# A change to a kernel

A Trainium2 kernel in Tile. Each change is traced through the code before it is run; then its result is given, and at the end why.

## The inputs

From the reference program:

~~~python
kernel_name = 'mk_gnn_ffn_d2_gnn_r8_2027c5'
~~~

The reference program's inputs, by name, type and shape:

~~~text
x: float32 [1250, 512]
src: int32 [41250]
dst: int32 [41250]
L0_gnn_wc: float32 [512, 512]
L0_gnn_wn: float32 [512, 512]
L0_gnn_bias: float32 [512]
L0_ffn_ln_g: float32 [512]
L0_ffn_ln_b: float32 [512]
L0_ffn_Wq: float32 [512, 512]
L0_ffn_Wk: float32 [512, 512]
L0_ffn_Wv: float32 [512, 512]
L0_ffn_Wo: float32 [512, 512]
L0_ffn_qn_g: float32 [64]
L0_ffn_kn_g: float32 [64]
L0_ffn_gate_W: float32 [512, 8]
L0_ffn_gate_b: float32 [8]
L0_ffn_W1: float32 [8, 512, 256]
L0_ffn_b1: float32 [8, 256]
L0_ffn_W2: float32 [8, 256, 512]
L0_ffn_b2: float32 [8, 512]
L1_gnn_W_self: float32 [512, 512]
L1_gnn_W_neigh: float32 [512, 512]
L1_gnn_bias: float32 [512]
L1_gnn_gamma: float32 [512]
L1_gnn_beta: float32 [512]
L1_ffn_pos_w: float32 [512, 1, 3]
L1_ffn_pos_b: float32 [512]
L1_ffn_qkv_w: float32 [1536, 512]
L1_ffn_qkv_b: float32 [1536]
L1_ffn_wo_w: float32 [512, 512]
L1_ffn_wo_b: float32 [512]
~~~

## The kernel

This version passes the check below. Parts that the changes do not touch are left out, as marked.

~~~python
from contextlib import ExitStack
import concourse.bass as bass
import concourse.tile as tile
from concourse import bass_isa, mybir
from concourse._compat import with_exitstack
from concourse.bass import ds
from concourse.masks import make_identity
F32 = mybir.dt.float32
F16 = mybir.dt.float16
BF16 = mybir.dt.bfloat16
F32R = mybir.dt.float32r
U16 = mybir.dt.uint16
# ... lines 13 to 16 left out
N = 1250
P = 125
T = N // P
D = 512
K = D // 128
H = 8
# ... lines 23 to 26 left out
NCK = NE // P
# ... lines 28 to 31 left out
WIN = 28
BACK = 12
BANK = 50
# ... lines 35 to 40 left out
def tile_general(ctx: ExitStack, tc: tile.TileContext, a: dict, out: bass.AP):
    nc = tc.nc
    PSUM = bass.MemoryType.PSUM
    const = ctx.enter_context(tc.tile_pool(name="const", bufs=1))
    keep = ctx.enter_context(tc.tile_pool(name="keep", bufs=1))
    wpool = ctx.enter_context(tc.tile_pool(name="wpool", bufs=3))
    work = ctx.enter_context(tc.tile_pool(name="work", bufs=2))
# ... lines 48 to 70 left out
    atf_pool = tc.tile_pool(name="atf", bufs=1)
    atf = atf_pool.__enter__()
    AT = atf.tile([P, T, N], F32, name="AT")
    with (
        tc.tile_pool(name="edges", bufs=1) as ix,
        tc.tile_pool(name="onehot", bufs=4) as oh,
        tc.tile_pool(name="ps_adj", bufs=2, space=PSUM) as ps_adj,
    ):
# ... lines 79 to 111 left out
        causal = const.tile([P, P], F32, name="causal")
        nc.gpsimd.memset(causal, 0.0)
        nc.gpsimd.affine_select(
            out=causal, in_=causal, compare_op=ALU.is_ge, fill=LOWEST, base=0,
# ... lines 116 to 139 left out
        nc.vector.tensor_scalar(below, low, float(P), d_min, op0=ALU.add, op1=ALU.is_gt)
# ... lines 141 to 155 left out
        for m in range(T):
            begin = nc.values_load(limits[0:1, 0, m : m + 1], min_val=0, max_val=NCK - GC)
            end = nc.values_load(limits[0:1, 1, m : m + 1], min_val=0, max_val=NCK)
# ... lines 159 to 162 left out
            with tc.For_i(begin, end, GC) as c_any:
# ... lines 164 to 179 left out
    psum = ctx.enter_context(tc.tile_pool(name="psum", bufs=3, space=PSUM))
    def ps_mm():
        return psum.tile([128, 512], F32, tag="mm", name="ps_mm")
    def ps_tp():
        return psum.tile([128, 512], F32, tag="tp", name="ps_tp", bufs=2)
    def ps_o():
        return psum.tile([128, 512], F32, tag="o", name="ps_o", bufs=2)
    def ps_sm():
        return psum.tile([128, 512], F32, tag="sm", name="ps_sm", bufs=1)
# ... lines 189 to 199 left out
        ps = ps_tp()
# ... lines 201 to 206 left out
    with tc.tile_pool(name="g0", bufs=1) as g0:
# ... lines 208 to 217 left out
        for t in range(T):
            cnt = ps_sm()
# ... lines 220 to 225 left out
            agg = ps_o()
# ... lines 227 to 252 left out
    def attend(scores, values, finish):
        steps = [(i, h) for i in range(T) for h in range(H)]
        made = {steps[0]: scores(*steps[0])}
        for n, (i, h) in enumerate(steps):
            if n + 1 < len(steps):
                made[steps[n + 1]] = scores(*steps[n + 1])
# ... lines 259 to 263 left out
    y_pool = tc.tile_pool(name="y0", bufs=1)
    y0 = y_pool.__enter__()
    yT = y0.tile([128, K, N], F32, name="yT")
    with tc.tile_pool(name="qkv0", bufs=1) as qkv0:
# ... lines 268 to 300 left out
        with tc.tile_pool(name="att0", bufs=2) as at0:
            row_state = {}
            def scores0(i, h):
                if h == 0:
                    sums = work.tile([P, H], F32, name="sums")
                    row_state[i] = (ps_o(), sums)
                sums = row_state[i][1]
                j, b = h // 2, h % 2 * DH
                n = (i + 1) * P
                s = at0.tile([P, N], F32, name="s")
                for t0 in range(0, i + 1, 4):
                    t1 = min(t0 + 4, i + 1)
                    ps = ps_mm()
                    nc.tensor.matmul(ps[:P, : (t1 - t0) * P], qT[b : b + DH, j, span(i, i + 1)],
                                     kT[b : b + DH, j, span(t0, t1)], start=True, stop=True)
                    if t1 == i + 1:
                        if t1 - 1 > t0:
                            nc.scalar.copy(s[:, span(t0, i)], ps[:P, : (i - t0) * P])
                        nc.vector.tensor_add(s[:, span(i, i + 1)], ps[:P, span(i - t0, i - t0 + 1)], causal)
                    else:
                        nc.scalar.copy(s[:, span(t0, t1)], ps[:P, : (t1 - t0) * P])
                nm = at0.tile([P, 1], F32, name="nm")
                nc.vector.tensor_reduce(nm, s[:, :n], AX.X, ALU.max, negate=True)
                nc.scalar.activation(s[:, :n], s[:, :n], AF.Exp, bias=nm, accum_out=sums[:, h : h + 1])
                return s
            def values0(i, h, probs):
                weighted_values(row_state[i][0], h, probs, V, i + 1, at0)
            def finish0(i):
                oT = attention_out(*row_state.pop(i), i)
                ps = ps_sm()
# ... lines 331 to 335 left out
            attend(scores0, values0, finish0)
    with tc.tile_pool(name="moe", bufs=2) as moe:
        gate = moe.tile([P, T, E], F32, name="gate", bufs=1)
        for t in range(T):
            ps = ps_sm()
# ... lines 341 to 355 left out
            ps = ps_o()
            nc.tensor.matmul(ps[:P], gT, b2, start=True, stop=True)
            nc.vector.tensor_add(X[:, t, :], X[:, t, :], ps[:P])
        for e in range(E):
# ... lines 360 to 377 left out
            for t in range(T):
                ps = ps_o()
# ... lines 380 to 385 left out
    with tc.tile_pool(name="g1", bufs=1) as g1, tc.tile_pool(name="adj", bufs=2) as adj:
# ... lines 387 to 396 left out
        for t in range(T):
# ... lines 398 to 411 left out
            agg = ps_o()
# ... lines 413 to 424 left out
    with tc.tile_pool(name="qkv1", bufs=1) as qkv1:
# ... lines 426 to 428 left out
        with tc.tile_pool(name="conv", bufs=1) as conv:
# ... lines 430 to 461 left out
        with tc.tile_pool(name="att1", bufs=2) as at1:
            row_state = {}
            def scores1(i, h):
                if h == 0:
                    sums = work.tile([P, H], F32, name="sums")
                    row_state[i] = (ps_o(), sums)
# ... lines 468 to 489 left out
            def finish1(i):
                oT = attention_out(*row_state.pop(i), i)
                ps = ps_sm()
# ... lines 493 to 504 left out
def tile_usual(ctx: ExitStack, tc: tile.TileContext, a: dict, out: bass.AP):
    nc = tc.nc
    PSUM = bass.MemoryType.PSUM
    def pool(name, bufs, side="right"):
        p = tc.tile_pool(name=name, bufs=bufs, side=side, reuse_waits="tile")
        return p, p.__enter__()
    def close(*pools):
        for p in pools:
            p.__exit__(None, None, None)
# ... lines 514 to 562 left out
    g0_pool, g0 = pool("g0", 1, "left")
# ... lines 564 to 598 left out
    ident_b = const.tile([128, 128], BF16, name="ident_b")
    nc.gpsimd.tensor_copy(ident_b, ident)
    causal = const.tile([P, P], BF16, name="causal")
    nc.gpsimd.memset(causal, 0.0)
    nc.gpsimd.affine_select(
        out=causal, in_=causal, compare_op=ALU.is_ge, fill=LOWEST, base=0,
# ... lines 605 to 624 left out
    psum_pool = tc.tile_pool(name="psum", bufs=3, space=PSUM, reuse_waits="tile")
    manual = tc.manual_schedule()
    manual.__enter__()
    oh_pool, oh = pool("onehot", 3)
    g0t_pool, g0t = pool("g0t", 3)
    with (
        tc.tile_pool(name="ps_adj", bufs=4, space=PSUM) as ps_adj,
        tc.tile_pool(name="ps_g0", bufs=3, space=PSUM) as ps_g0,
    ):
        def one_hots(r):
            c = slice(r * ROUND, (r + 1) * ROUND)
            hots = []
            for name, n, wanted in (("L", 128, loc_s), ("R", WIN * T, key)):
                hot = oh.tile([P, ROUND, n], F16, name=name)
                shape = [P, ROUND, n // 2, 2]
                nc.vector.tensor_tensor(hot.rearrange("p q (j i) -> p q j i", i=2),
                                        ids[:, None, :n].rearrange("p q (j i) -> p q j i", i=2).to_broadcast(shape),
                                        wanted[:, c, None, :].to_broadcast(shape), ALU.is_equal)
                hots.append(hot)
            return hots
        def clear_banks(r):
            for b in sorted({b for q in range(ROUND) for b in touched.get(r * ROUND + q, ())} - opened):
                opened.add(b)
                banks[b] = ps_adj.tile([128, BANK * T], F32, name="bank")
                nc.scalar.copy(banks[b], zero)
        def counts(r, L, R):
            for q in range(ROUND):
                c = r * ROUND + q
                w0 = first_dst(c)
                for b in touched[c]:
                    d0, d1 = max(w0, b * BANK), min(w0 + WIN, (b + 1) * BANK)
                    nc.tensor.matmul(banks[b][:, (d0 - b * BANK) * T : (d1 - b * BANK) * T], L[:, q, :],
                                     R[:, q, (d0 - w0) * T : (d1 - w0) * T], start=False, stop=(c == final[b]),
                                     skip_group_check=True)
        def keep_counts(r):
            for b in sorted(banks):
                if final[b] < (r + 1) * ROUND:
                    got = banks.pop(b)[:P].rearrange("p (d s) -> p s d", s=T)
                    nc.scalar.copy(CT[:, :, b * BANK : (b + 1) * BANK], got)
        def node_stats(t):
            mv, rs = stats(g0t, X[:, t, :])
            hs[t] = (mv, rs)
        def node_norm(t):
            mv, rs = hs[t]
            hs[t] = g0t.tile([P, D], F32, name="h0", bufs=2)
            nc.vector.tensor_scalar(hs[t], X[:, t, :], mv[:, 0:1], rs, op0=ALU.subtract, op1=ALU.mult)
        def node_turn(t):
            ps = ps_g0.tile([128, 512], F32, tag="tp", name="ps_tp0", bufs=1)
            h = hs.pop(t)
            for k in range(K):
                nc.tensor.transpose(ps[:, k * P : (k + 1) * P], h[:, k * 128 : (k + 1) * 128], ident[:P, :P])
            hTs[t] = g0t.tile([128, K, P], F32, name="hT0")
            nc.scalar.copy(hTs[t], ps[:, : K * P].rearrange("p (k n) -> p k n", k=K))
        def node_product(t, w):
            ps = ps_g0.tile([128, 512], F32, tag="mm", name="ps_mm0")
            for k in range(K):
                nc.tensor.matmul(ps[:P], hTs[t][:, k, :], w[:, k, :], start=(k == 0), stop=(k == K - 1))
            return ps[:P]
        def node_near(t):
            ps = node_product(t, w_n)
            late.append(lambda: split(nb_hi[:, t, :], nb_lo[:, t, :], ps))
        def node_own(t):
            ps = node_product(t, w_c)
            late.append(lambda: nc.vector.tensor_add(X[:, t, :], X[:, t, :], ps))
        steps0 = (node_stats, node_norm, node_turn, node_near, node_own)
        order = sorted((1.0 + 2.85 * t + (0.0, 1.0, 1.5, 2.5, 3.8)[i], i, t) for t in range(T) for i in range(5))
        late, banks, touched, hs, hTs = [], {}, {}, {}, {}
        for c in range(NCK):
            for b in range(N // BANK):
                if max(first_dst(c), b * BANK) < min(first_dst(c) + WIN, (b + 1) * BANK):
                    touched.setdefault(c, []).append(b)
        final = {b: max(c for c in touched if b in touched[c]) for b in range(N // BANK)}
        rounds = NCK // ROUND
        opened = set()
        clear_banks(0)
        made = {0: one_hots(0), 1: one_hots(1)}
        for r in range(rounds):
            if r + 2 < rounds:
                made[r + 2] = one_hots(r + 2)
            while late:
                late.pop(0)()
            clear_banks(r + 1)
            counts(r, *made.pop(r))
            keep_counts(r)
            while order and (order[0][0] <= r or r == rounds - 1):
                _, i, t = order.pop(0)
                steps0[i](t)
        while late:
# ... lines 713 to 726 stand in the diff
            nc.tensor.transpose(ps[:, k * P : (k + 1) * P], x[:, k * 128 : (k + 1) * 128], ident[:P, :P])
        return ps[:, : K * P].rearrange("p (k n) -> p k n", k=K)
    def product(ps, xT, t, w):
        for k in range(K):
            nc.tensor.matmul(ps, xT[:, k, span(t, t + 1)], w[:, k, :], start=(k == 0), stop=(k == K - 1))
    def summed(ps, ad):
        for n, (t, part) in enumerate((t, part) for t in range(T) for part in (nb_hi, nb_lo)):
            nc.tensor.matmul(ps, ad[:, t, :], part[:, t, :], start=(n == 0), stop=(n == 2 * T - 1))
    w_k = load_w(a["Wk"], "w_k")
    w_v = load_w(a["Wv"], "w_v")
    y_pool, y0 = pool("y0", 1)
    qT = yT = y0.tile([128, K, N], F32, name="yT")
    stacks_pool, stacks_p = pool("stacks", 3)
    work_pool, work = pool("work", 2)
    adj_pool, adj = pool("adj", 2)
    nc.vector.memset(deg, 0.0)
    ads, cnts, hs, hTs = {}, {}, {}, {}
    def adj_turn(t):
        if t >= T:
            return
        ads[t] = adj.tile([P, T, P], F32R, name="ad")
        for h in range(2):
            ps = ps_tp(F16)
            for d in range(5):
                nc.tensor.transpose(ps[:P, d * 128 : d * 128 + P], CT[:, t, span(5 * h + d, 5 * h + d + 1)], ident16[:P, :P])
            nc.scalar.copy(ads[t][:, 5 * h : 5 * h + 5, :],
                           ps[:P, : 5 * 128].rearrange("p (t n) -> p t n", n=128)[:, :, :P])
        junk = adj.tile([P, N], F16, name="junk", bufs=1)
        cnts[t] = adj.tile([P, 1], F32, name="cnt")
        nc.scalar.activation(junk, CT[:, t, :], AF.Identity, accum_out=cnts[t])
    def adj_sum(t):
        nc.gpsimd.tensor_add(X[:, t, :], X[:, t, :], bias0)
        rc = cnts.pop(t)
        nc.vector.tensor_scalar(rc, rc, 1.0, None, op0=ALU.max)
        nc.vector.reciprocal(rc, rc)
        part = adj.tile([P, T], F32, name="part")
        ad = ads.pop(t)
        nc.vector.tensor_reduce(part, ad.bitcast(F32), AX.X, ALU.add)
        nc.vector.tensor_add(deg, deg, part)
        agg = ps_o()
        summed(agg[:P], ad)
        nc.vector.scalar_tensor_tensor(X[:, t, :], agg[:P], rc, X[:, t, :], op0=ALU.mult, op1=ALU.add)
    def norm0(t):
        if t >= T:
            return
        hs[t] = work.tile([P, D], F32, name="h")
        norm(hs[t], X[:, t, :])
    def again0(t):
        if t >= T:
            return
        h = hs[t]
        hs[t] = work.tile([P, D], F32, name="u")
        norm(hs[t], h)
    def turn0(t):
        if t >= T:
            return
        hT = work.tile([128, K, P], F32, tag="xT4", name="hT_t")
        ps = transposed(hs.pop(t))
        for k in range(K):
            nc.scalar.activation(hT[:, k, :], ps[:, k, :], AF.Identity,
                                 bias=ln_b[:, k : k + 1], scale=ln_g[:, k : k + 1])
        hTs[t] = hT
    adj_turn(0)
    for t in range(T):
        adj_turn(t + 1)
        adj_sum(t)
        if 2 <= t < 4:
            norm0(t - 2)
# ... lines 795 to 801 stand in the diff
    V = V_all[:P].rearrange("p (t d) -> p t d", t=T)
    kn_gs = const.tile([128, 1], F32, name="kn_gs")
    nc.vector.tensor_scalar(kn_gs, kn_g, float(DH) ** 0.5, None, op0=ALU.mult)
    def project0(t, w):
        ps = ps_mm()
        product(ps[:P], hTs[t], 0, w)
        return ps
    def squares0(ps):
        sq = work.tile([P, D], F32, name="sq")
        nc.scalar.square(sq, ps[:P])
        ss = work.tile([P, H], F32, name="ss")
        nc.vector.tensor_reduce(ss, sq.rearrange("p (h d) -> p h d", h=H), AX.X, ALU.add)
        nc.vector.tensor_scalar(ss, ss, 1e-12, None, op0=ALU.add)
        nc.vector.reciprocal(ss, ss)
        return ss
    def scaled0(ps, ss):
        xn = work.tile([P, H, DH], F32, tag="heads", name="xn")
        nc.vector.tensor_mul(xn, ps[:P].rearrange("p (h d) -> p h d", h=H),
                             ss[:, :, None].to_broadcast([P, H, DH]))
        return xn
    def keep_q0(t, xn):
        nc.vector.tensor_scalar(qT[:, :, span(t, t + 1)], transposed(xn.rearrange("p h d -> p (h d)")),
                                qn_g, None, op0=ALU.mult)
    def keep_k0(t, ps):
        for a_, (own, other) in enumerate(PAIRS):
            hi, lo = (K2[r, a_::2, span(t, t + 1)] for r in (own, other))
# ... lines 828 to 834 stand in the diff
    def halves0(n):
        if not on(n):
            return
        i, j = steps[n]
        S = stacks[n] = stacks_p.tile([128, 2, 2, P], F32R, name="stacks")
        for a_, (own, other) in enumerate(PAIRS):
            hi, lo = S[own, 0, a_, :], S[own, 1, a_, :]
            q = qT[own, j, span(i, i + 1)]
            nc.scalar.copy(hi, q)
# ... lines 844 to 849 stand in the diff
        if turned_k is not None:
            keep_k0(t - 1, turned_k)
        if t == T - 1:
            for n in range(3):
                halves0(n)
        norm0(t + 2)
        q_ss = squares0(q)
        turn0(t + 1)
        nc.scalar.sqrt(q_ss, q_ss)
        k = project0(t, w_k)
        qn = scaled0(q, q_ss)
        again0(t + 2)
# ... lines 862 to 867 stand in the diff
        turned_k = transposed(kn.rearrange("p h d -> p (h d)"))
        hTs.pop(t)
    keep_k0(T - 1, turned_k)
    nc.vector.tensor_reduce(edges, deg, AX.X, ALU.add)
    nc.vector.tensor_scalar(deg, deg, 1.0, None, op0=ALU.max)
    nc.vector.reciprocal(deg, deg)
    close(work_pool)
    psum_pool.__exit__(None, None, None)
    experts = {}
    gate_pool, gate_p = pool("gate", 1)
    gate = gate_p.tile([P, T, E], F32, name="gate")
    b2 = gate_p.tile([4 * E, D], F32, name="b2")
# ... lines 880 to 917 stand in the diff
            s = score[n, a_][:, : (steps[n][0] + 1) * P]
            nm = at0.tile([P, 1], F32, tag=f"nm{a_}", name="nm")
            nc.vector.tensor_reduce(nm, s, AX.X, ALU.max, negate=True)
            score[n, a_] = (s, nm)
        def weights0(n, a_):
            if not on(n):
                return
            if a_ == 0:
                sums[n] = at0.tile([P, 2], F32, name="sums0")
            s, nm = score.pop((n, a_))
            e = es[n, a_] = at0.tile([P, N], F32, tag=f"e{a_}", name="e")
            nc.scalar.activation(e[:, : (steps[n][0] + 1) * P], s, AF.Exp, bias=nm, accum_out=sums[n][:, a_ : a_ + 1])
        def sums_over0(n):
            if not on(n):
                return
            nc.vector.reciprocal(sums[n], sums[n])
            rb = at0.tile([P, 2, DH], F32, name="rb0")
            nc.gpsimd.tensor_copy(rb, sums[n][:, :, None].to_broadcast([P, 2, DH]))
            sums[n] = rb.rearrange("p h d -> p (h d)")
        def turns0(n):
            if not on(n):
                return []
            i, j = steps[n]
            pT = pTs[n] = at0.tile([P, 2, T, P], F32, name="pT")
            def turn(m, a_, t0, t1):
                ps = ps_t0.tile([128, 512], F32, tag="t", name="ps_t0")
                for t in range(t0, t1):
                    nc.tensor.transpose(ps[:P, span(t - t0, t - t0 + 1)], es[n, a_][:, span(t, t + 1)], ident[:P, :P])
                dest, got = pT[:, a_, t0:t1, :], ps[:P, : (t1 - t0) * P].rearrange("p (t n) -> p t n", n=P)
                if m in (3, 5):
                    nc.vector.tensor_copy(dest, got)
                else:
                    nc.scalar.copy(dest, got)
            blocks = [(a_, t0) for a_ in range(2) for t0 in range(0, i + 1, 4)]
            return [lambda m=m, a_=a_, t0=t0: turn(m, a_, t0, min(t0 + 4, i + 1)) for m, (a_, t0) in enumerate(blocks)]
        def values0(n, part):
            if not on(n):
                return
            i, j = steps[n]
            if part == 0:
                outs[n] = ps_o0.tile([128, 512], F32, tag="o", name="O")
                nc.tensor.transpose(outs[n][:, 256 : 256 + P], sums.pop(n), ident[:P, :P])
            for t in range((i + 1) * part // 3, (i + 1) * (part + 1) // 3):
                for a_ in range(2):
                    h = 2 * j + a_
                    nc.tensor.matmul(outs[n][a_ * DH : (a_ + 1) * DH, :P], V[:, t, h * DH : (h + 1) * DH],
                                     pTs[n][:, a_, t, :], start=(t == 0), stop=(t == i))
        def fills0(n):
            if n not in FILL:
                return []
            f, t0, t1 = FILL[n]
            w1 = experts[0][0]
            ps = shared[0][:, 1024 : 1024 + (t1 - t0) * P]
            def fill(k):
                nc.tensor.matmul(ps, w1[:, k, f * 128 : (f + 1) * 128], yT[:, k, span(t0, t1)],
                                 start=(k == 0), stop=(k == K - 1))
                if k == K - 1:
                    nc.vector.tensor_copy(part(f, t0, t1), ps)
            return [lambda k=k: fill(k) for k in range(K)]
        def scale0(n):
            if not on(n):
                return
            i, j = steps[n]
            if j == 0:
                oTs[i] = at0.tile([128, K, P], F32, name="oT0")
            R = at0.tile([128, P], F32, name="R0")
            nc.scalar.copy(R, outs[n][:, 256 : 256 + P])
            nc.vector.tensor_mul(oTs[i][:, j, :], outs.pop(n)[:, :P], R)
            if j == K - 1:
                rest.extend((i, f) for f in range(K))
        def project0(ps=None):
            if not rest and not gated:
                return
            if ps is None:
                ps = ps_o0.tile([128, 512], F32, tag="o", name="O")
            i = f = g = None
            if rest:
                i, f = rest.pop(0)
                for k in range(K):
                    nc.tensor.matmul(ps[:, :P], w_o[:, k, f * 128 : (f + 1) * 128], oTs[i][:, k, :],
                                     start=(k == 0), stop=(k == K - 1))
            if gated:
                g = gated.pop(0)
                for k in range(K):
                    nc.tensor.matmul(ps[:P, 128 : 128 + E], yT[:, k, span(g, g + 1)], gate_w[:, k, :],
                                     start=(k == 0), stop=(k == K - 1))
            quarter.append((i, f, g, ps))
        def finish0():
            while quarter:
                i, f, g, ps = quarter.pop(0)
                if f is not None:
                    nc.vector.tensor_copy(yT[:, f, span(i, i + 1)], ps[:, :P])
                if f == K - 1:
# ... lines 1011 to 1020 stand in the diff
            fills = fills0(n)
            def turn(last=False):
                for f in turns if last else turns[:1]:
                    f()
                del turns[: len(turns) if last else 1]
                for f in fills if last else fills[:1]:
                    f()
                del fills[: len(fills) if last else 1]
            largest0(n, 0)
            turn()
            values0(n - 2, 0)
            if len(turns) > 2:
                turn()
            weights0(n, 0)
            largest0(n, 1)
            values0(n - 2, 1)
            if len(turns) > 3:
                turn()
            scores0(n + 1, 0)
            weights0(n, 1)
            if len(turns) > 1:
                turn()
            values0(n - 2, 2)
            sums_over0(n)
            scale0(n - 2)
            if len(turns) > 1:
                turn()
            scores0(n + 1, 1)
            turn(last=True)
            halves0(n + 3)
            project0()
            if n == 2:
                nc.scalar.copy(b2_h, b2)
                nc.vector.tensor_sub(b2.bitcast(F32R), b2, b2_h.bitcast(F32))
                for i in (1, 3):
                    r = slice(i * E, (i + 1) * E)
                    nc.sync.dma_start(b2_h[r, :].bitcast(F32), b2[r, :])
            if n in (8, 16):
# ... lines 1059 to 1070 stand in the diff
        nc.vector.tensor_sub(gate, gate, top[:, :, None].to_broadcast([P, T, E]))
        nc.scalar.activation(gate, gate, AF.Exp)
        nc.vector.tensor_reduce(top, gate, AX.X, ALU.add)
        nc.vector.reciprocal(top, top)
        nc.vector.tensor_mul(gate, gate, top[:, :, None].to_broadcast([P, T, E]))
        halves = moe.tile([P, T, 4, E], F32R, name="halves", bufs=1)
        for i in range(2):
            nc.vector.tensor_copy(halves[:, :, i, :], gate)
        for i in range(2):
            nc.vector.tensor_sub(halves[:, :, 2 + i, :], gate, halves[:, :, i, :].bitcast(F32))
        gT = moe.tile([4 * E, T, P], F32R, name="gT", bufs=1)
        def turn_gate(t0, t1):
            ps = ps_tp()
            for t in range(t0, t1):
                nc.tensor.transpose(ps[: 4 * E, span(t - t0, t - t0 + 1)],
                                    halves[:, t, :, :].rearrange("p i e -> p (i e)").bitcast(F32), ident[:P, :P])
            nc.vector.tensor_copy(gT[:, t0:t1, :], ps[: 4 * E, : (t1 - t0) * P].rearrange("p (t n) -> p t n", n=P))
        def biases(t):
            ps = ps_sm()
            nc.tensor.matmul(ps[:P], gT[:, t, :], b2_h, start=True, stop=True)
            nc.vector.tensor_add(X[:, t, :], X[:, t, :], ps[:P])
        def hidden(e, hid, w1, f, t0, t1):
            n = (t1 - t0) * P
            ps = ps_mm()
            for k in range(K):
                nc.tensor.matmul(ps[:, :n], w1[:, k, f * 128 : (f + 1) * 128], yT[:, k, span(t0, t1)],
                                 start=(k == 0), stop=(k == K - 1))
            c = e * (FF // 128) + f
            nc.scalar.activation(hid[:, f, span(t0, t1)], ps[:, :n], AF.Gelu_apprx_tanh, bias=b1[:, c : c + 1])
        def outputs(e, hid, w2, t):
            ps = ps_o()
            for f in range(FF // 128):
                nc.tensor.matmul(ps[:P], hid[:, f, span(t, t + 1)], w2[:, f, :],
                                 start=(f == 0), stop=(f == FF // 128 - 1))
            nc.vector.scalar_tensor_tensor(X[:, t, :], ps[:P], gate[:, t, e : e + 1], X[:, t, :],
                                           op0=ALU.mult, op1=ALU.add)
        for e in range(E):
            if e + 2 < E:
                experts[e + 2] = load_expert(e + 2)
            elif e + 2 == E:
                w_s = load_w(a["W_self"], "w_s")
            else:
                w_m = load_w(a["W_neigh"], "w_m")
            w1, w2 = experts.pop(e)
            hid = moe.tile([128, FF // 128, N], F32, name="hid")
            late = CHUNKS[1:] + CHUNKS[:1] if e == 0 else CHUNKS
            for f in range(FF // 128):
                for t0, t1 in late:
                    if e == 0 and t0 > 0:
                        nc.scalar.activation(hid[:, f, span(t0, t1)], part(f, t0, t1),
                                             AF.Gelu_apprx_tanh, bias=b1[:, f : f + 1])
                        continue
                    hidden(e, hid, w1, f, t0, t1)
            if e == 0:
                for c in CHUNKS:
                    turn_gate(*c)
            for t in (t for c in late for t in range(*c)):
                outputs(e, hid, w2, t)
                if e == 0:
                    biases(t)
            if e == 0:
                manual.__exit__(None, None, None)
                close(qkv0_pool)
    close(gate_pool, stacks_pool, y_pool)
    rows1_pool, rows1 = pool("rows1", 1)
    bias1 = row(a["bias1"], "bias1", pool=rows1)
    gamma = row(a["gamma"], "gamma", pool=rows1)
    beta1 = row(a["beta"], "beta1", pool=rows1)
    v_b = row(a["v_b"], "v_b", pool=rows1)
    wo_b = row(a["wo_b"], "wo_b", pool=rows1)
    slots_pool, slots = pool("slots", 1)
    xc_pool, xc = pool("xc", 1)
    work_pool, work = pool("work1", 2)
    g1_pool, g1 = pool("g1", 1, "left")
    adj_pool, adj = pool("adj1", 2, "left")
    nb_hi = g1.tile([P, T, D], F32R, name="nb_hi1")
    nb_lo = g1.tile([P, T, D], F32R, name="nb_lo1")
    slot = slots.tile([128, T, D], F32, name="slot")
    hT = slot[:, :, : K * (P + 2)].rearrange("p t (k n) -> p t k n", k=K)
    inT = slot[:, :, : K * P].rearrange("p t (k n) -> p t k n", k=K)
# ... lines 1151 to 1156 left out
        ps = ps_mm()
# ... lines 1158 to 1163 left out
    manual.__enter__()
# ... lines 1165 to 1171 left out
        ps = ps_mm()
# ... lines 1173 to 1175 left out
    def adj_sum1(t):
        aggs[t] = ps_o()
# ... lines 1178 to 1219 left out
    def project1_(t0, t1, w, *fs):
        n = (t1 - t0) * P
        for f in fs:
# ... lines 1223 to 1230 left out
            for i, (own, other) in enumerate(PAIRS):
                hi, lo = (K2[r, 2 * f + i, span(t0, t1)] for r in (own, other))
# ... lines 1233 to 1255 left out
    close(adj_pool, g1_pool, atu_pool)
    qkv1_pool, qkv1 = pool("qkv1", 1, "left")
    qT = qkv1.tile([128, K, N], F32, name="qT1")
    K2 = qkv1.tile([128, H, N], F32R, name="K2")
# ... lines 1260 to 1268 left out
    close(work_pool)
# ... lines 1270 to 1285 left out
    close(xc_pool, slots_pool, rows1_pool, wpool_pool, rows_pool)
    psum_pool.__exit__(None, None, None)
# ... lines 1288 to 1293 left out
    with (
        tc.tile_pool(name="att1", bufs=2, side="right", reuse_waits="tile") as at1,
        tc.tile_pool(name="ps_s1", bufs=1, space=PSUM) as ps_s1,
        tc.tile_pool(name="ps_t1", bufs=1, space=PSUM) as ps_t1,
        tc.tile_pool(name="ps_o1", bufs=1, space=PSUM) as ps_o1,
    ):
        signs = at1.tile([P, T * H], F32, name="signs", bufs=1)
        steps = [(i, j) for i in range(T) for j in range(K)]
        last = len(steps) - 1
        score, found, bests, es, pTs, outs, turned = {}, {}, {}, {}, {}, {}, {}
        def halves1(i, a_):
            if i >= T:
                return
            if a_ == 0:
                stacks[i] = at1.tile([128, 2, H, P], F32R, name="stacks")
            S = stacks[i]
            own, other = PAIRS[a_]
            hi, lo = S[own, 0, a_::2, :], S[own, 1, a_::2, :]
# ... lines 1312 to 1314 left out
            nc.sync.dma_start(S[other, 1, a_::2, :].bitcast(F32), hi.bitcast(F32))
            nc.sync.dma_start(S[other, 0, a_::2, :].bitcast(F32), lo.bitcast(F32))
        def scores1(n, a_, *chunks):
            if n > last:
                return
            i, j = steps[n]
            h = 2 * j + a_
            if (n, a_) not in score:
                score[n, a_] = ps_s1.tile([P, 3 * 512], F32, tag=f"S{a_}", name="S")
            for c in chunks:
                n0, n1 = c * 512, min(c * 512 + 512, N)
                for x in range(2):
                    nc.tensor.matmul(score[n, a_][:, n0:n1], stacks[i][:, x, h, :], K2[:, h, n0:n1],
                                     start=(x == 0), stop=(x == 1))
        def first1(n, a_):
            if n > last:
                return
            i, j = steps[n]
# ... lines 1333 to 1338 left out
            nc.vector.max(out=top[:, 0:8], in_=score[n, a_][:, :N])
# ... lines 1340 to 1343 left out
        def without1(n, a_):
# ... lines 1345 to 1348 left out
            nc.vector.match_replace(out=rest, in_to_replace=top[:, 0:8], in_values=score[n, a_][:, :N],
# ... lines 1350 to 1359 left out
        def weights1(n, a_):
# ... lines 1361 to 1363 left out
            nc.scalar.activation(e, score[n, a_][:, :N], AF.Exp, bias=found[n, a_][0])
            es[n, a_] = e
        def select1(n, a_):
# ... lines 1367 to 1369 left out
            nc.scalar.activation(sg, score.pop((n, a_))[:, :N], AF.Sign, bias=found.pop((n, a_)),
# ... lines 1371 to 1416 left out
        def values1(n, t0, t1):
            if not 0 <= n <= last:
                return
            i, j = steps[n]
# ... lines 1421 to 1429 left out
        def outputs1(n):
            if not 0 <= n <= last:
                return
            i, j = steps[n]
# ... lines 1434 to 1450 left out
        stacks, sums, oTs, ys, projected = {}, {}, {}, {}, []
        with tc.manual_schedule():
# ... lines 1453 to 1455 left out
            for n in range(len(steps) + 3):
# ... lines 1457 to 1469 left out
                if n <= last and c < 2:
                    halves1(steps[n][0] + 1, c)
# ... lines 1472 to 1521 left out
    close(wo_pool, qkv1_pool, keep_pool, const_pool)
# ... lines 1523 to 1577 left out
~~~

## The check

Each version is built for the chip and then run in the instruction-level simulator with its race detector on. The run must end, and the outputs must be finite and agree with the reference within bounds. A version can fail by a data race, a semaphore race, a deadlock, NaN or inf, wrong values, a read of memory that it has not written, or a refusal by the build. The simulator fills memory that was never written with NaN and refuses most reads of bytes that still belong to an earlier tile. Tile gives a tile its slot at its first write; tiles of one tag take their slots in the order in which the code first writes them, while other ready work may be reordered; a deadlock over slots is found when the kernel is built. The race detector takes semaphore waits and drains, with what follows from them, as order. Queue order serves between TensorE's matmuls and transposes, except in the row-tile case below; on another engine it does not order a compute instruction's write after an earlier compute instruction's read, whatever the distance. It also counts as data races, when nothing orders them, two engines on one PSUM bank and 32-partition quadrant, reads included; two matmuls from different row tiles of one tiling mode into one bank and quadrant; and two Pool instructions in which different Q7 cores both read or both write the same 16 partitions, the cores being counted from each operand's start partition. A wait on an engine's compute instruction covers its earlier compute instructions. Most reads of SBUF or PSUM bytes last written under another tensor's name are refused, padding included.

## Change 1, to the kernel above

~~~diff
--- before.py
+++ after.py
@@ -713,14 +713,16 @@
             late.pop(0)()
     close(g0t_pool, oh_pool, ix_pool)
     psum = psum_pool.__enter__()
+    psum_o_pool = tc.tile_pool(name="psum_o", bufs=3, space=PSUM, side="right", reuse_waits="tile")
+    psum_o = psum_o_pool.__enter__()
     def ps_mm():
         return psum.tile([128, 512], F32, tag="mm", name="ps_mm")
     def ps_tp(dtype=F32):
         return psum.tile([128, 512 * 4 // mybir.dt.size(dtype)], dtype, tag="tp", name="ps_tp", bufs=2)
     def ps_o():
-        return psum.tile([128, 512], F32, tag="o", name="ps_o", bufs=2)
+        return psum_o.tile([128, 512], F32, tag="o", name="ps_o", bufs=2)
     def ps_sm():
-        return psum.tile([128, 512], F32, tag="sm", name="ps_sm", bufs=1)
+        return psum_o.tile([128, 512], F32, tag="sm", name="ps_sm", bufs=1)
     def transposed(x):
         ps = ps_tp()
         for k in range(K):
@@ -795,7 +797,7 @@
             again0(t - 2)
         if t == 5:
             turn0(0)
-    close(adj_pool, g0_pool)
+    close(adj_pool, g0_pool, psum_o_pool)
     qkv0_pool, qkv0 = pool("qkv0", 1, "left")
     K2 = qkv0.tile([128, H, N], F32R, name="K2")
     V_all = qkv0.tile([128, T * D], F32, name="V")
@@ -828,7 +830,7 @@
             nc.scalar.activation(hi, ps[own], AF.Copy, scale=kn_gs[own])
             nc.vector.scalar_tensor_tensor(lo, ps[own], kn_gs[own], hi.bitcast(F32),
                                            op0=ALU.mult, op1=ALU.subtract)
-    steps = [(i, j) for i in (8, 9, 7, 6, 5, 4, 3, 2, 1, 0) for j in range(K)]
+    steps = [(i, j) for i in (7, 9, 8, 6, 5, 4, 3, 2, 1, 0) for j in range(K)]
     stacks, score, es, pTs, outs, oTs, sums, rest = {}, {}, {}, {}, {}, {}, {}, []
     def on(n):
         return 0 <= n < len(steps)
@@ -844,6 +846,32 @@
             nc.gpsimd.tensor_sub(lo, q, hi.bitcast(F32))
             nc.sync.dma_start(S[other, 1, a_, :].bitcast(F32), hi.bitcast(F32))
             nc.sync.dma_start(S[other, 0, a_, :].bitcast(F32), lo.bitcast(F32))
+    SMALL = 6 * K
+    FILL = {26: (0, 8, 10), 29: (1, 8, 10), 32: (0, 4, 8), 35: (1, 4, 8)}
+    ps_s0a_pool = tc.tile_pool(name="ps_s0a", bufs=1, space=PSUM, side="right", reuse_waits="tile")
+    ps_s0 = {0: ps_s0a_pool.__enter__()}
+    shared = [None]
+    def scores0(n, a_):
+        if not on(n):
+            return
+        i, j = steps[n]
+        end = (i + 1) * P
+        if n < SMALL:
+            ps = score[n, a_] = ps_s0[a_].tile([128, 3 * 512], F32, name="S")[:P]
+        else:
+            if a_ == 0:
+                shared[0] = ps_s0[n % 2].tile([128, 3 * 512], F32, name="S")
+            ps = score[n, a_] = shared[0][:P, a_ * 512 : a_ * 512 + 512]
+        for n0 in range(0, end, 512):
+            n1 = min(n0 + 512, end)
+            for x in range(2):
+                w = n0 + (n1 - n0 + 1) // 2 * 2
+                nc.tensor.matmul(ps[:, n0:w], stacks[n][:, x, a_, :], K2[:, 2 * j + a_, n0:w],
+                                 start=(x == 0), stop=(x == 1))
+                d0 = max(n0, i * P)
+                if x == 0 and d0 < n1:
+                    nc.tensor.matmul(ps[:, d0:n1], ident_b[:P, :P], causal[:, d0 - i * P : n1 - i * P],
+                                     start=False, stop=False, skip_group_check=True)
     turned_k = None
     for t in range(T):
         q = project0(t, w_q)
@@ -862,6 +890,8 @@
         k_ss = squares0(k)
         nc.scalar.sqrt(k_ss, k_ss)
         keep_q0(t, qn)
+        if t == T - 1:
+            scores0(0, 0)
         v = project0(t, w_v)
         kn = scaled0(k, k_ss)
         nc.scalar.copy(V[:, t, :], v[:P])
@@ -880,38 +910,15 @@
     for i in range(4):
         nc.sync.dma_start(b2[i * E : (i + 1) * E, :], a["b2"])
     b2_h = gate_p.tile([4 * E, D], F32R, name="b2_h")
-    SMALL = 6 * K
-    FILL = {26: (0, 8, 10), 29: (1, 8, 10), 32: (0, 4, 8), 35: (1, 4, 8)}
     parts = [V_all[:, 4 * D + f * 6 * P : 4 * D + (f + 1) * 6 * P] for f in range(2)]
     def part(f, t0, t1):
         return parts[f][:, span(t0 - 4, t1 - 4)]
     with (
         tc.tile_pool(name="att0", bufs=2, side="right", reuse_waits="tile") as at0,
-        tc.tile_pool(name="ps_s0", bufs=1, space=PSUM, reuse_waits="tile") as ps_s0,
+        tc.tile_pool(name="ps_s0b", bufs=1, space=PSUM, reuse_waits="tile") as ps_s0b,
         tc.tile_pool(name="ps_t0", bufs=1, space=PSUM, reuse_waits="tile") as ps_t0,
         tc.tile_pool(name="ps_o0", bufs=1, space=PSUM, reuse_waits="tile") as ps_o0,
     ):
-        def scores0(n, a_):
-            if not on(n):
-                return
-            i, j = steps[n]
-            end = (i + 1) * P
-            if n < SMALL:
-                ps = score[n, a_] = ps_s0.tile([128, 3 * 512], F32, tag=f"S{a_}", name="S")[:P]
-            else:
-                if a_ == 0:
-                    shared[0] = ps_s0.tile([128, 3 * 512], F32, tag=f"S{n % 2}", name="S")
-                ps = score[n, a_] = shared[0][:P, a_ * 512 : a_ * 512 + 512]
-            for n0 in range(0, end, 512):
-                n1 = min(n0 + 512, end)
-                for x in range(2):
-                    w = n0 + (n1 - n0 + 1) // 2 * 2
-                    nc.tensor.matmul(ps[:, n0:w], stacks[n][:, x, a_, :], K2[:, 2 * j + a_, n0:w],
-                                     start=(x == 0), stop=(x == 1))
-                    d0 = max(n0, i * P)
-                    if x == 0 and d0 < n1:
-                        nc.tensor.matmul(ps[:, d0:n1], ident_b[:P, :P], causal[:, d0 - i * P : n1 - i * P],
-                                         start=False, stop=False, skip_group_check=True)
         def largest0(n, a_):
             if not on(n):
                 return
@@ -1011,10 +1018,10 @@
                     gated.append(i)
                 if g is not None:
                     nc.vector.tensor_add(gate[:, g, :], ps[:P, 128 : 128 + E], gate_b)
-        quarter, gated, shared, extra = [], [], [None], []
+        quarter, gated = [], []
+        ps_s0[1] = ps_s0b
         w_o = load_w(a["Wo"], "w_o")
-        for a_ in range(2):
-            scores0(0, a_)
+        scores0(0, 1)
         for n in range(len(steps) + 2):
             finish0()
             turns = turns0(n - 1)
@@ -1059,12 +1066,13 @@
                 experts[n // 8 - 1] = load_expert(n // 8 - 1)
         finish0()
         while rest or gated:
-            S = ps_s0.tile([128, 3 * 512], F32, tag="S0", name="S")
+            S = ps_s0[0].tile([128, 3 * 512], F32, name="S")
             for b in range(3):
                 project0(S[:, b * 512 : b * 512 + 512])
             finish0()
+    close(ps_s0a_pool)
     psum_pool = tc.tile_pool(name="psum_moe", bufs=3, space=PSUM, reuse_waits="tile")
-    psum = psum_pool.__enter__()
+    psum = psum_o = psum_pool.__enter__()
     with tc.tile_pool(name="moe", bufs=2, side="right") as moe:
         top = moe.tile([P, T], F32, name="top", bufs=1)
         nc.vector.tensor_reduce(top, gate, AX.X, ALU.max)
~~~

### Trace

1. The diff, hunk by hunk.
- Hunk 1: opens PSUM pool `psum_o` (right side) after `psum`; tags `o` (2 slots) and `sm` (1 slot) move into it; `mm` (3) and `tp` (2) stay in `psum`.
- Hunk 2: `psum_o_pool` is closed after the adjacency loop, with `adj_pool` and `g0_pool`.
- Hunk 3: `steps` begins with query tiles 7, 9, 8 in place of 8, 9, 7.
- Hunk 4: `SMALL`, `FILL`, `shared` and `scores0` move ahead of the projection loop; new PSUM pool `ps_s0a` (right side, one `[128, 1536]` fp32 tile, 3 banks); `ps_s0` becomes a dict of pools.
- Hunk 5: `scores0(0, 0)` is issued in trip t = 9, after `keep_q0(t, qn)`; it reads `stacks[0]`, `K2`, `ident_b`, `causal`.
- Hunk 6: the old `scores0` goes; pool `ps_s0` is replaced by `ps_s0b`.
- Hunk 7: `ps_s0[1] = ps_s0b`; only `scores0(0, 1)` remains before the loop; the list `extra` is dropped.
- Hunk 8: the tail takes `S` from `ps_s0[0]`; `ps_s0a_pool` is closed; `psum_o` is rebound to the `psum_moe` pool.

2. Do the PSUM banks fit? The Trainium skill, page "PSUM — Partial Sum Buffer", gives 8 banks of 2 KiB per partition; a `[128, 512]` fp32 tile is one bank.
- Adjacency phase: `psum` holds mm 3 + tp 2 = 5, `psum_o` holds o 2, and sm 1 at most: 8 or fewer.
- Projection phase: 5 + `ps_s0a` 3 = 8, since hunk 2 has closed `psum_o`.
- Attention phase: `psum_pool.__exit__` frees 5; `ps_s0b` 3 + `ps_t0` 1 + `ps_o0` 1 = 5, beside `ps_s0a` 3: 8.
- Expert phase: `ps_s0a` closed, `psum_moe` holds 3 + 2 + 2 + 1 = 8.
Every phase is at or under 8.

3. Is a closed pool used? Between hunk 2 and hunk 8 the printed code calls `ps_mm` (`project0(t, w)`) and `ps_tp` (`transposed`), both on `psum`. Attention uses `ps_t0`, `ps_o0` and `ps_s0[...]`. `biases` and `outputs` call `ps_sm` and `ps_o` after `psum = psum_o = psum_pool.__enter__()`, and both closures look the name up at the call. The `adj_sum1` call comes before the last `psum_pool.__exit__`. On the right side the PSUM pools open and close one at a time: `psum_o`, then `ps_s0a`. `extra` occurs in no printed line.

4. What has `stacks[0]` when the early call reads it? `steps[0]` = (7, 0). In trip t = 9, `halves0(0..2)` runs before `scores0(0, 0)` and reads `qT[own, j, span(7, 8)]` for j = 0, 1, 2, written by `keep_q0(7, qn)` in trip 7. For a_ = 0 the matmul reads `stacks[0][:, x, 0, :]`: own partitions come from `nc.scalar.copy(hi, q)` and `tensor_sub(lo, ...)`, the other partitions from the two `dma_start` lines. All 128 partitions are written under `stacks`, and Tile makes the matmul follow them.

5. What has `K2` at that point? `keep_k0(t - 1, turned_k)` at the top of trip 9 writes `span(8, 9)`, so columns 0..1124 are covered in program order; `keep_k0(T - 1, ...)` for 1125..1249 comes after the loop. With i = 7, `end` = 1000.
- n0 = 0: n1 = 512, w = 512.
- n0 = 512: n1 = 1000, w = 512 + (489 // 2) * 2 = 1000.
The highest column read is 999, inside tile 7. The old first tile, i = 8, would have given end = 1125, n0 = 1024, w = 1024 + (102 // 2) * 2 = 1126, reading column 1125 before its write; hunk 3 removes that case.

6. Are all partitions of `K2` written? `keep_k0` as printed writes `hi` to `K2[own, ...]` and `lo` to `K2[other, ...]` for both pairs, so heads 0..7 get both halves for tile t − 1. The read `K2[:, 0, 0:1000]` is of tiles 0..7, head 0, finished by trip 8.

7. The causal term for i = 7: `d0 = max(n0, 875)`. For n0 = 0, 875 < 512 is false. For n0 = 512, d0 = 875 < 1000, so `causal[:, 0:125]` is added to `ps[:, 875:1000]`, in the tile's second bank. The x = 0 matmul with `start=True` clears that bank's bits and sets them on columns 512..999; the mask and the x = 1 matmul then add. The same page says a first-flagged matmul clears bits only in the bank holding its output, so the interleaved `project0(t, w_v)` and `transposed` groups, in `psum` banks, leave these sums alone.

8. Does the early matmul race on its banks? The `ps_s0a` banks were last held by `psum_o` tiles, read by the `scalar_tensor_tensor` in `adj_sum(9)`. Both pools carry `reuse_waits="tile"`, the same setting under which `psum` handed its banks to the old `ps_s0`. Beyond that, trip 9's `q` and `k` projections precede it on TensorE, and Tile's waits for `hTs[9]` descend through `norm0(9)` from `X[:, 9, :]`, which that same instruction wrote. On TensorE the neighbours contract over 125 or 128 partitions starting at partition 0 and write other banks. No other engine touches `S` until `largest0(0, 0)`.

9. Slot order and deadlock. `ps_s0a` has one slot, tag `S`: first write score (0, 0), then (1, 0) after `weights0(0, 0)` has read it, as tag `S0` did before. For n ≥ 24, `ps_s0[n % 2]` alternates as `S{n % 2}` did: n = 24 takes pool a after (23, 0), n = 25 pool b after (23, 1), n = 39 pool b. `fills0` at n = 26 writes `shared[0][:, 1024:1274]`, still the third bank. The early matmul depends on `halves0(0)` and `keep_k0(7)` only, both earlier in program order, so no cycle forms; `stacks` slot 0 of 3 is reused by `halves0(3)` after `scores0(0, 1)`.

10. Does the new order of `steps` break a value? `qT` and `yT` are one tile. `finish0` writes `yT` of tile i only after `scale0` of step (i, 3), long after `halves0` read all four j of that tile. Tile 9's `qT` is first read by `halves0(4)` at n = 1, after `keep_q0(9)`. Steps 8..11 (i = 8) read `K2` column 1125, written by then. `SMALL` = 24 still covers tiles 7, 9, 8, 6, 5, 4. `FILL` at n = 26 needs `yT` of tiles 8 and 9: tile 8's last step is 11, `scale0(11)` runs at n = 13, `project0()` pops its four entries at n = 13..16, and `finish0` completes at n = 17. The `parts` region of `V_all` is overwritten from n = 26, after the last large-tile `values0(23, ...)` at n = 25.

11. Weighing. Banks fit in every phase, no closed pool is used, slot order is unchanged, and the reordering keeps every producer ahead of its reader. The riskiest new access is the early `K2[:, 0, n0:w]` read, closed by `steps` starting at tile 7, which gives w = 1000, below the 1125 columns already written. The remaining risk is the builder's placing of two-sided PSUM pools at exactly 8 banks. The version should pass.

Verdict before the run: it passes the check (chance of passing: 82 in 100).

### Result

The version passed the check. It also gave the right result on a Trainium2 chip.

## Why change 1 passed

A near version read memory that it had not written, or went out of bounds:

~~~text
RuntimeError: Attempt to read data for sbuf tensor K2_1715 (id: 218) accessed memory that's potentially conflicting with
  - nb_hi_77 (line 564, id: 10)
~~~

From that version to this one:

~~~diff
--- before.py
+++ after.py
@@ -831,5 +831,5 @@
             nc.vector.scalar_tensor_tensor(lo, ps[own], kn_gs[own], hi.bitcast(F32),
                                            op0=ALU.mult, op1=ALU.subtract)
-    steps = [(i, j) for i in (8, 9, 7, 6, 5, 4, 3, 2, 1, 0) for j in range(K)]
+    steps = [(i, j) for i in (7, 9, 8, 6, 5, 4, 3, 2, 1, 0) for j in range(K)]
     stacks, score, es, pTs, outs, oTs, sums, rest = {}, {}, {}, {}, {}, {}, {}, []
     def on(n):
~~~

The change issues `scores0(0, 0)` in trip t = 9, before `keep_k0(T - 1, turned_k)`. At that point `keep_k0` has written `K2` for tiles 0 to 8, columns 0..1124.

The deciding rule is in the code: `w = n0 + (n1 - n0 + 1) // 2 * 2` rounds each matmul's width up to an even count, so an odd chunk reads one `K2` column past `end`. With `steps` starting at tile 7, `end` = 1000 and the last chunk gives w = 512 + 488 = 1000. The highest column read is 999, already written.

The near version starts at tile 8: `end` = 1125, n0 = 1024, w = 1024 + 102 = 1126. Column 1125 belongs to tile 9 and is not yet written. `qkv0` opens on the left after `close(adj_pool, g0_pool, psum_o_pool)`, so those bytes likely still hold a `g0` tile; the message names `K2_1715` read against `nb_hi_77`, and the check refuses bytes last written under another name. The message names no instruction, but in the printed code this matmul is the only read of `K2` that reaches a column ahead of its write.

The original kernel also began at tile 8, but called `scores0(0, a_)` after `keep_k0(T - 1, turned_k)`. Readers of the scores stop at `(steps[n][0] + 1) * P`, so the extra column would likely be unused on a chip (not run).

The trace in hindsight. Two steps hold a false detail, and neither changes the verdict. Step 8 says the `ps_s0a` banks were last held by `psum_o` tiles, but no printed line calls `ps_sm` before `psum_o_pool` is closed, so `psum_o` tiles account for two banks and `ps_s0a` takes three. Step 9 says the early matmul depends on `halves0(0)` and `keep_k0(7)` only, but `scores0(0, 0)` reads `K2` as written by `keep_k0` for tiles 0 to 7, and also `ident_b` and `causal`; all of these are written earlier in program order. Step 5 decided it: its w = 1000 for tile 7 and w = 1126 for tile 8 recount correctly, and the near version's message on `K2_1715` fits the read it predicted.

The result settles step 11's doubt about two-sided PSUM pools at exactly 8 banks, and the race and deadlock questions of steps 8 and 9. Step 3 rested partly on left-out lines, for `extra` and for the later `ps_o` users. Step 4 took `PAIRS`, whose definition is left out, to cover all 128 partitions. Step 8 guessed what `reuse_waits="tile"` does and took `norm` from left-out lines.

To carry over. When a matmul is hoisted ahead of the last write of an operand, compute the columns it really reads, including any rounding of the width to an even count, and compare them with the columns written by that point in program order.
